# A change to a kernel

A Trainium2 kernel in Tile. Each change is traced through the code before it is run; then its result is given, and at the end why.

## The kernel

This version passes the check below. Parts that the changes do not touch are left out, as marked.

~~~python
import itertools
import math
from contextlib import ExitStack, nullcontext
import numpy as np
import concourse.bass as bass
import concourse.tile as tile
from concourse import mybir
from concourse.ap import dram_disjoint_views
from concourse.masks import make_identity
# ... lines 10 to 15 stand in the diff
OP = mybir.AluOpType
PSUM = bass.MemoryType.PSUM
DRAM = bass.MemoryType.DRAM
P = 128
M0, M1 = 64, 32
V = 3 * M1
F = M0 + V
NT = 3
GB = 6
NTAB = 4
AHEAD = 3
WT = 3
WN = 32
BW = 25
WP = 2
NBIN = 256
CAP = 512
DW = 24
GN = 500
GP = 512
# ... lines 36 to 41 stand in the diff
    return n + P
@with_exitstack
def gnn_kernel(ctx: ExitStack, tc: tile.TileContext, a: dict, out: bass.AP):
    nc = tc.nc
    x = a["x"]
    N = x.shape[0]
    ET = a["src"].shape[1]
    E = ET * P
    T1W = F + M1 + 3 * M0
    oC1, oS1, oB1 = 0, M1, M1 + F
    ROWS = -(-(N + P + 1) // P) * P
    const = ctx.enter_context(tc.tile_pool(name="const", bufs=1))
    dram = ctx.enter_context(tc.tile_pool(name="dram", bufs=1, space=DRAM))
    T1 = dram.tile([ROWS, T1W], F32, name="T1")
    T0 = dram.tile([N + DW, 5 * F], F32, name="T0s")
    NG = -(-N // GN)
    hT = dram.tile([NG, F, GP], F32, name="hT")
    hX = dram.tile([NG, 3, M0, GP], BF16, name="hX")
    hV = dram.tile([NG, 3, 2 * M1, GP], BF16, name="hV")
    xs = dram.tile([N, F], F32, name="xs")
    hs = dram.tile([N, F], F32, name="hs")
    msgs = dram.tile([E + CAP, F + 1], F32, name="msgs")
    agg = [dram.tile([ROWS, F], F32, name=f"wagg{j}") for j in range(2)]
    ident = const.tile([P, P], F32, name="ident")
    make_identity(nc, ident)
    zero = const.tile([P, 400], F32, name="zero")
# ... lines 68 to 72 left out
        for lo, hi, s in scales:
# ... lines 74 to 77 left out
    def index(pool, n):
        t = pool.tile([P, ET], I32, name=n + "_i")
        nc.sync.dma_start(t, a[n])
        return t
    def edge_attr(pool):
        t = pool.tile([P, ET, 4], F32, name="attr")
        nc.sync.dma_start(t, a["attr4"])
        return t
    def iota(name, pattern, base, step, dtype=F32, pool=const):
        t = pool.tile([P] + [c for _, c in pattern], dtype, name=name)
        nc.gpsimd.iota(t, pattern=pattern, base=base, channel_multiplier=step,
                       allow_small_or_imprecise_dtypes=True)
# ... lines 90 to 96 stand in the diff
    pair_i = const.tile([P, NP], I32, name="pair_i")
    nc.scalar.dma_start(pair_i, a["pairs"].to_broadcast([P, NP]))
# ... lines 99 to 104 stand in the diff
    start_f = const.tile([P, NBIN], F32, name="start_f")
    start_i = const.tile([1, NBIN], I32, name="start_i")
    def check(cp, cpp):
        nc.sync.dma_start(src_i, a["src"])
        dst_i = index(cp, "dst")
        src_f = cp.tile([P, ET], F32, name="src_f")
        nc.vector.tensor_copy(src_f, src_i)
        q_i = cp.tile([P, ET], I32, name="q_i")
        r = cp.tile([P, ET], F32, name="r")
        r2 = cp.tile([P, ET], F32, name="r2")
# ... lines 115 to 117 left out
        nc.vector.scalar_tensor_tensor(r, qb, -float(BW), src_f, op0=OP.mult, op1=OP.add)
        nc.vector.tensor_single_scalar(r2, r, 0.0, op=OP.is_lt)
        nc.vector.tensor_sub(qb, qb, r2)
        nc.vector.tensor_single_scalar(r2, r, float(BW), op=OP.is_ge)
        nc.vector.tensor_add(qb, qb, r2)
        nc.vector.tensor_copy(q_i, qb)
        EP = -(-ET // 8) * 8
# ... lines 125 to 128 left out
        for j, (op, v) in enumerate(((OP.arith_shift_right, 4), (OP.bitwise_and, 15))):
            nc.vector.tensor_single_scalar(dig, q_i, v, op=op)
            nc.vector.tensor_copy(digb[:, :ET], dig)
            o = cp.tile([P, EP // 8, 16, 8], BF16, name="dig0") if j == 0 else \
                cp.tile([P, 16, EP // 8, 8], BF16, name="dig1")
# ... lines 134 to 164 left out
        base_f = cp.tile([P, NW], F32, name="base_f")
        nc.vector.tensor_copy(base_f, base_i)
        pair_f = cp.tile([P, NP], F32, name="pair_f")
# ... lines 168 to 176 left out
        nc.vector.tensor_tensor(rel[:, :full].rearrange("p (w t) -> p w t", t=WT),
                                dst_f[:, :full].rearrange("p (w t) -> p w t", t=WT),
                                base_f[:, :ET // WT, None].to_broadcast([P, ET // WT, WT]), op=OP.subtract)
        if full < ET:
            nc.vector.tensor_scalar_sub(rel[:, full:], dst_f[:, full:], base_f[:, NW - 1:NW])
        nc.vector.tensor_tensor(r.rearrange("p (w t) -> p w t", t=WP), dst_f.rearrange("p (w t) -> p w t", t=WP),
                                pair_f[:, :, None].to_broadcast([P, NP, WP]), op=OP.subtract)
        bad = cp.tile([P, ET], F32, name="bad")
        nc.vector.tensor_single_scalar(bad, rel, 0.0, op=OP.is_lt)
        for v, lim, op in ((rel, WN - 1, OP.is_gt), (r, DW - 1, OP.is_gt), (r, 0, OP.is_lt)):
            nc.vector.scalar_tensor_tensor(bad, v, float(lim), bad, op0=op, op1=OP.add)
        nc.vector.scalar_tensor_tensor(bad, dst_f, float(N), bad, op0=OP.is_lt, op1=OP.mult)
        near = cp.tile([P, NW], F32, name="near")
# ... lines 190 to 228 stand in the diff
        for b, (c, rows) in enumerate(bl):
            nc.tensor.transpose(p[:w, c:c + rows], h[:rows, b, lo:hi], ident[:rows, :rows])
        t = pool.tile([w, 4 * P], F32, name=name)
        n = sum(bl[-1])
        nc.scalar.copy(t[:, :n], p[:w, :n])
# ... lines 234 to 243 stand in the diff
            if hi > lo and rows:
                d = rows_of(tab, r0 + lo * P, (hi - lo) * rows, rows)
                if store:
                    eng.dma_start(d, t[:rows, lo:hi])
                else:
                    eng.dma_start(t[:rows, lo:hi], d)
# ... lines 250 to 256 stand in the diff
            hi = min(lo + P, ROWS)
# ... lines 258 to 343 stand in the diff
            row = iota("row", [[0, 1]], 0, 1, pool=wp)
            upto = wp.tile([P, P], BF16, name="upto")
            every = wp.tile([P, P], F16, name="every")
            less = wp.tile([P, P], F32, name="less")
            nc.vector.tensor_scalar(less, lane, row, None, op0=OP.is_gt)
            nc.vector.scalar_tensor_tensor(upto, ident, float(OWN), less, op0=OP.mult, op1=OP.add)
            nc.gpsimd.memset(every, 1.0)
            off = wp.tile([P, 1], F32, name="off")
            nc.gpsimd.memset(off, -float(OWN))
            lo_i = wp.tile([P, NBIN], I32, name="lo_i")
            hi_i = wp.tile([P, NBIN], I32, name="hi_i")
# ... lines 355 to 357 left out
            lo_f = wp.tile([P, NBIN], F32, name="lo_f")
            hi_f = wp.tile([P, NBIN], F32, name="hi_f")
            nc.vector.tensor_copy(lo_f, lo_i)
            nc.vector.tensor_copy(hi_f, hi_i)
            seen = deep.tile([P, NBIN], F16, name="seen")
            nc.vector.scalar_tensor_tensor(seen, lo_f, row, hi_f, op0=OP.is_gt, op1=OP.add)
            views = dram_disjoint_views(msgs, NV)
            G = 2 * WP
# ... lines 366 to 376 stand in the diff
                                  .to_broadcast([DW, 5, nb]))
                wide[b] = dstb, attb
            def load(i):
                t0, nt = steps[i]
                if t0 % CB == 0:
# ... lines 382 to 390 stand in the diff
                made[i] = [tws]
            def sides(i):
                t0, nt = steps[i]
                dstb, attb = wide[t0 // CB]
                ds, hots = [], []
                for w in range(t0 // WP, (t0 + nt) // WP):
                    o = (w * WP % CB) * P
                    d = pool.tile([5 * DW, WP, P], F32, name="d", bufs=6)
                    nc.vector.scalar_tensor_tensor(d.rearrange("p t e -> p (t e)"), dstb[:, o:o + WP * P],
                                                   pairl[:5 * DW, w:w + 1], attb[:, o:o + WP * P],
                                                   op0=OP.is_equal, op1=OP.mult)
                    ds.append(d)
                for t in range(t0, t0 + nt):
                    hot = deep.tile([P, NBIN], BF16, name="hot")
                    nc.vector.tensor_scalar(hot, binb, qb[:, t:t + 1], None, op0=OP.is_equal)
                    before = state["seen"]
                    state["seen"] = deep.tile([P, NBIN], F16, name="seen")
                    nc.vector.tensor_tensor(state["seen"], before, hot, op=OP.add)
                    hots.append((before, hot))
                made[i] += [ds, hots]
# ... lines 411 to 435 stand in the diff
                for j in range(nt):
                    nc.gpsimd.indirect_dma_start(
                        out=views[(t0 + j) % NV][:, :], out_offset=bass.IndirectOffsetOnAxis(ap=pos_i[:, j:j + 1], axis=0),
                        in_=rec[:, j], in_offset=None)
            with tc.manual_schedule(engines={mybir.EngineType.PE, mybir.EngineType.DVE, mybir.EngineType.Activation}):
                n = len(steps)
                for i in range(3):
                    load(i)
                for i in range(n + 2):
                    if i + 3 < n:
                        load(i + 3)
                    if i < n:
# ... lines 448 to 453 stand in the diff
        with ExitStack() as s:
            wp = s.enter_context(tc.tile_pool(name="uw", bufs=1))
            pool = s.enter_context(tc.tile_pool(name="u", bufs=1))
            two = s.enter_context(tc.tile_pool(name="u2", bufs=2))
            recs = s.enter_context(tc.tile_pool(name="ur", bufs=3))
            wide = s.enter_context(tc.tile_pool(name="ux", bufs=2))
            prod = s.enter_context(tc.tile_pool(name="prod", bufs=4))
            pair = s.enter_context(tc.tile_pool(name="pair", bufs=5))
            pprod = s.enter_context(tc.tile_pool(name="pprod", bufs=2))
            py = s.enter_context(tc.tile_pool(name="py", bufs=2, space=PSUM))
            pu = s.enter_context(tc.tile_pool(name="pu", bufs=1, space=PSUM))
            pt = s.enter_context(tc.tile_pool(name="pt", bufs=2, space=PSUM))
            f0, f1 = 1.0 / math.sqrt(5120.0), 1.0 / 64.0
            def scaled(name, scale):
                t = weight(wp, name)
# ... lines 469 to 495 left out
            mv = wp.tile([P, 4, 2], F32, name="umv")
            nc.gpsimd.memset(mv, 0.0)
            eps = wp.tile([P, 1], F32, name="eps")
            nc.gpsimd.memset(eps, EPS)
            last = []
            quads = [(g, q) for g, (_, n) in enumerate(groups) for q in range(0, n // BW, 4)]
            got = {}
            def fetch(k):
# ... lines 504 to 508 left out
                for b in range(nq):
                    with tc.issue_after(last[-1]) if last else nullcontext():
                        at = nc.sync.value_load(start_i[0:1, b0 + b:b0 + b + 1], min_val=0, max_val=E)
                    last.append(nc.sync.dma_start(got[g, q][:, b], msgs[bass.ds(at, CAP), :]
                                                  .rearrange("(p i) f -> p i f", i=4)).ins)
            def sums(g, a):
                r0, n = groups[g]
                qs = [(q, min(4, n // BW - q)) for q in range(0, n // BW, 4)]
                hots, ags = [], []
                def ones(q, nq):
                    rl = two.tile([P, 4, 4], F32, name="rl")
                    nc.scalar.activation(rl[:, :nq], got[g, q][:, :nq, :, F], AF.Copy, scale=-1.0,
                                         bias=float(r0 + q * BW))
# ... lines 522 to 542 left out
                    p = pt.tile([P, 4 * P], F32, name="ptr")
# ... lines 544 to 565 left out
                        p = pt.tile([P, 4 * P], F32, name="ptr")
# ... lines 567 to 592 left out
            class Group:
# ... lines 594 to 613 left out
                    xb = self.early[c] = wide.tile([P, 2, 4 * P], F32, name="xb")
# ... lines 615 to 633 left out
                            pr = prod.tile([P, 3, 4 * P], F32, name="pr")
# ... lines 635 to 669 left out
                def back(self):
                    r0, n = self.r0, self.n
                    bl = blocks_of(n)
                    nb, most = len(bl), bl[0][1]
# ... lines 674 to 678 left out
                    xo = pool.tile([P, 4, F], F32, name="uxo")
# ... lines 680 to 682 left out
                    ps = {}
# ... lines 684 to 686 left out
                            p = ps[b] = pt.tile([P, 4 * P], F32, name="ptr")
# ... lines 688 to 694 left out
                    st = pool.tile([P, 4, 6], F32, name="st")
# ... lines 696 to 700 left out
                    sd = pool.tile([P, 4], F32, name="sd")
# ... lines 702 to 704 left out
                    rs = pool.tile([P, 4], F32, name="rs")
                    nc.vector.reciprocal(rs[:most, :nb], sd[:most, :nb])
                    nm = pool.tile([P, 2, 4], F32, name="unm")
                    for b in range(nb):
                        nc.scalar.activation(nm[:most, 0, b:b + 1], mv[:most, b, 0:1], AF.Copy,
                                             scale=rs[:most, b:b + 1])
                    nc.scalar.mul(nm[:most, 1, :nb], nm[:most, 0, :nb], -1.0)
                    h = pool.tile([P, 4, F], F32, name="uh")
                    for b, (_, rows) in enumerate(bl):
                        nc.scalar.activation(h[:rows, b], xo[:rows, b], AF.Relu,
                                             bias=nm[:rows, 1, b:b + 1], scale=rs[:rows, b:b + 1])
# ... lines 716 to 721 left out
                        p = pt.tile([P, 4 * P], F32, name="ptr")
# ... lines 723 to 729 left out
                    for b in range(nb + 1):
                        if b < nb:
                            c, rows = bl[b]
                            p = ps[b] = pt.tile([P, 4 * P], F32, name="ptr")
                            nc.tensor.matmul(p[:rows, 0:96], ts[0][:, c:c + rows], n0, start=True, stop=True)
                            nc.tensor.matmul(p[:rows, 96:384], ts[1][:, c:c + rows], n1, start=True, stop=True)
                        if b:
                            c, rows = bl[b - 1]
                            tt = pool.tile([P, T1W], F32, name="utt", bufs=2)
                            nc.scalar.copy(tt[:rows], ps.pop(b - 1)[:rows, :T1W])
                            nc.sync.dma_start(T1[r0 + c:r0 + c + rows, :], tt[:rows])
                        yield
            eng = mybir.EngineType
            with tc.manual_schedule(engines={eng.PE, eng.DVE, eng.Activation, eng.Pool}):
                R = len(plan)
                stream = [(g, kind, c) for g in range(len(groups)) for kind, c in plan]
# ... lines 746 to 751 stand in the diff
                    if grp.done():
                        backs.append(grp.back())
                        next(backs[-1])
                for k in range(3):
                    fetch(k)
                gs = {0: Group(0)}
                for _ in gs[0].sums:
# ... lines 759 to 764 stand in the diff
                        gs[rows[0][1]].repeat(rows.pop(0)[2])
                    while early and early[0][0] <= i + 2 and early[0][1] == g:
                        gs[g].ahead(early.pop(0)[2])
                    if r == 2:
                        while queue and queue[0][2] is not gs[g]:
                            pop()
                    for item in gs[g].first(kind, c):
                        queue.append((g, i + later[kind], gs[g], item))
# ... lines 773 to 775 left out
                    while queue and queue[0][1] <= i and queue[0][2].begun:
                        pop()
                    for _ in range((2, 2, 0, 1)[r % 4] if r >= 3 and g + 1 < len(groups) else 0):
                        next(gs[g + 1].sums, end)
                    for _ in range((1, 2, 0, 1)[r % 4]):
                        while backs and next(backs[0], end) is end:
                            backs.pop(0)
                    if r == R - 1 and g + 1 < len(groups):
                        for _ in gs[g + 1].sums:
# ... lines 785 to 791 stand in the diff
    def early(pool):
        e = {"blk": {}, "attr": {}, "pool": pool}
        K = GB * 16
        rad = e["rad"] = pool.tile([K + 1, GB * F], F32, name="wrad")
        for r in (slice(0, K), slice(K, K + 1)):
            nc.scalar.dma_start(rad[r], a["rad"][r])
        def piece(k, pool):
            t0 = k * CH * GB
            nt = min(CH * GB, ET - t0)
# ... lines 801 to 812 left out
    def windows(e):
        with ExitStack() as s:
# ... lines 815 to 818 left out
            pm = s.enter_context(tc.tile_pool(name="wpm", bufs=2, space=PSUM))
            pa = s.enter_context(tc.tile_pool(name="wpa", bufs=1, space=PSUM))
# ... lines 821 to 824 left out
            state = {}
# ... lines 826 to 835 left out
            def gate(u):
# ... lines 837 to 840 left out
                ps = []
# ... lines 842 to 848 left out
            def messages(u, ps):
# ... lines 850 to 866 left out
                tb = pool.tile([P, GB, 3, M0], F32, name="wtb")
# ... lines 868 to 926 left out
    def last():
        with tc.tile_pool(name="fw", bufs=1) as wp, tc.tile_pool(name="f", bufs=3) as pool, \
                tc.tile_pool(name="fp1", bufs=2, space=PSUM) as pt, tc.tile_pool(name="fp2", bufs=2, space=PSUM) as pm:
# ... lines 930 to 950 left out
    def general():
        with ExitStack() as gs:
            const = gs.enter_context(tc.tile_pool(name="gconst", bufs=1))
            keep = gs.enter_context(tc.tile_pool(name="gkeep", bufs=1))
            parts(const, keep)
    def parts(const, keep):
# ... lines 957 to 961 left out
        NG = -(-NB // 4)
        T0 = dram.tile([ROWS, T0W], F32, name="gT0")
        T1 = dram.tile([ROWS, T1W], F32, name="gT1")
        agg = [[dram.tile([ROWS, F], F32, name=f"agg{l}_{j}") for j in range(NTAB)] for l in range(2)]
        idx_i = {k: index(const, k) for k in ("src", "dst")}
        rowno = const.tile([P, 1], F32, name="rowno")
        nc.gpsimd.iota(rowno, pattern=[[0, 1]], base=N, channel_multiplier=1,
                       allow_small_or_imprecise_dtypes=True)
# ... lines 970 to 980 left out
        def norm_relu(pool, xt, dst, nb, rows):
            mv = pool.tile([P, 4, 2], F32, name="mv")
            st = pool.tile([P, 4, 6], F32, name="st")
            for b in range(nb):
                nc.vector.bn_stats(st[:rows, b], xt[:rows, b])
                nc.vector.bn_aggr(mv[:rows, b], st[:rows, b])
            sd = pool.tile([P, 4], F32, name="sd")
            nc.vector.tensor_scalar_add(sd[:rows, :nb], mv[:rows, :nb, 1], EPS)
            nc.scalar.activation(sd[:rows, :nb], sd[:rows, :nb], AF.Sqrt)
            rs = pool.tile([P, 4], F32, name="rs")
            nc.vector.reciprocal(rs[:rows, :nb], sd[:rows, :nb])
            nm = pool.tile([P, 4], F32, name="nm")
            nc.vector.scalar_tensor_tensor(nm[:rows, :nb], mv[:rows, :nb, 0], -1.0, rs[:rows, :nb],
                                           op0=OP.mult, op1=OP.mult)
            for b in range(nb):
                nc.scalar.activation(dst[:rows, b], xt[:rows, b], AF.Relu,
                                     bias=nm[:rows, b:b + 1], scale=rs[:rows, b:b + 1])
        def transposed(pool, psum, h, nb, rows, lo, hi, name, eng):
            p = psum.tile([P, 4 * P], F32, name="ptr")
# ... lines 1000 to 1011 left out
        with tc.tile_pool(name="pwp", bufs=1) as pwp:
# ... lines 1013 to 1019 left out
        groups = []
        for g in range(NG):
            r0 = g * 4 * P
# ... lines 1023 to 1029 left out
        for tab, w in ((T0, T0W), (T1, T1W)):
            for lo in range(N, ROWS, P):
                hi = min(lo + P, ROWS)
                for c in range(0, w, 400):
                    nc.scalar.dma_start(tab[lo:hi, c:min(c + 400, w)], zero[:hi - lo, :min(400, w - c)])
        with tc.tile_pool(name="a", bufs=2) as pool, tc.tile_pool(name="ap1", bufs=2, space=PSUM) as pt, \
                tc.tile_pool(name="ap2", bufs=2, space=PSUM) as pm:
            for g, r0, n, nb, rows in groups:
                xt = pool.tile([P, 4, F], F32, name="xt", bufs=3)
                nc.sync.dma_start(xt[:rows, :nb], rows_of(x, r0, n, rows))
                h = hh[g]
                norm_relu(pool, xt, h, nb, rows)
                nc.vector.tensor_add(xh[g][:rows], xt[:rows, :nb], h[:rows])
                s = transposed(pool, pt, h, nb, rows, 0, M0, "sT", "v")
                v = transposed(pool, pt, h, nb, rows, M0, F, "vT", "s")
                tt = pool.tile([P, 4, T0W], F32, name="tt")
                for b in range(nb):
                    c = slice(b * rows, (b + 1) * rows)
                    pp = pm.tile([P, 1024], F32, name="pp")
                    for lo, lhs, w in ((0, s, m0[:, 0:64]), (64, v, m1[:, 0:96]),
                                       (160, s, m0[:, 64:128]), (224, v, m1[:, 96:192]),
                                       (512, s, m0[:, 128:160]), (544, v, m1[:, 192:384])):
                        nc.tensor.matmul(pp[:rows, lo:lo + w.shape[1]], lhs[:, c], w, start=True, stop=True)
                    nc.vector.tensor_copy(tt[:rows, b, 0:oC0], pp[:rows, 0:oC0])
# ... lines 1054 to 1060 stand in the diff
            oC, oB = (oC0, oB0) if layer == 0 else (oC1, oB1)
            frm, to = ("dst", "src") if layer == 0 else ("src", "dst")
            cs, cv = (3, 0) if layer == 0 else (0, 1)
            with ExitStack() as s:
                once = s.enter_context(tc.tile_pool(name="once", bufs=1))
                attr = edge_attr(once)
                ixf = once.tile([P, ET], F32, name="ixf")
                nc.vector.tensor_copy(ixf, idx_i[to])
                sp = once.tile([P, ET], F32, name="sp")
                nc.vector.tensor_scalar(sp, ixf, -1.0, rowno, op0=OP.mult, op1=OP.add)
# ... lines 1071 to 1107 left out
                for u, (t0, nt) in enumerate(tiles):
# ... lines 1109 to 1113 left out
                    same = pool.tile([P, NT, P], F32, name="same")
# ... lines 1115 to 1132 left out
                    tb = pool.tile([P, NT, 3, M0], F32, name="tmpb")
# ... lines 1134 to 1167 left out
        with ExitStack() as s:
            wp = s.enter_context(tc.tile_pool(name="wp", bufs=1))
            pool = s.enter_context(tc.tile_pool(name="c", bufs=1))
            two = s.enter_context(tc.tile_pool(name="c2", bufs=2))
            prod = s.enter_context(tc.tile_pool(name="prod", bufs=6))
            py = s.enter_context(tc.tile_pool(name="py", bufs=4, space=PSUM))
            pu = s.enter_context(tc.tile_pool(name="pu", bufs=1, space=PSUM))
            pt = s.enter_context(tc.tile_pool(name="pt", bufs=2, space=PSUM))
            def big(name, shape, lo, hi, src, scale):
# ... lines 1177 to 1190 left out
            pick = wp.tile([V, V, M1], F32, name="pick")
            nc.vector.tensor_copy(pick, ident[:V, :V, None].to_broadcast([V, V, M1]))
            d0 = wp.tile([P, 2, M0], F32, name="d0")
            nc.vector.tensor_copy(d0, ident[:, None, M0:P].to_broadcast([P, 2, M0]))
            d1 = wp.tile([V, 3, 4, M1], F32, name="d1")
            for k in range(3):
                nc.vector.tensor_copy(d1[:, k], ident[:V, None, M1 * k:M1 * k + M1].to_broadcast([V, 4, M1]))
            s0 = wp.tile([P, 62 + P], F32, name="s0")
            nc.gpsimd.memset(s0, 0.0)
            for i in range(2):
                nc.gpsimd.memset(s0[64 * i:64 * i + 64, 62 + i:63 + i], 1.0)
            s1 = wp.tile([P, 92 + V], F32, name="s1")
            nc.gpsimd.memset(s1, 0.0)
# ... lines 1204 to 1210 stand in the diff
                h = hh[g]
                xan = pool.tile([P, 4, P], F32, name="xan")
                a1n = pool.tile([P, 4, V], F32, name="a1n")
                nc.scalar.copy(xan[:rows, :nb, 0:M0], h[:rows, :, 0:M0])
                nc.vector.tensor_add(xan[:rows, :nb, M0:P], A[:, :, 0:M0], B[:, :, 0:M0])
                nc.vector.tensor_add(a1n[:rows, :nb], A[:, :, M0:F], B[:, :, M0:F])
                xa = transposed(two, pt, xan, nb, rows, 0, P, "xa", "s")
                x1 = transposed(two, pt, h, nb, rows, M0, F, "x1", "s")
                a1 = transposed(pool, pt, a1n, nb, rows, 0, V, "a1", "s")
                def spread(where, name, pickd, src):
                    p = pt.tile([P, 4 * P], F32, name="ptr")
# ... lines 1222 to 1229 left out
            def products(sides, between):
# ... lines 1231 to 1255 left out
                for i, (w, rhs, after) in enumerate(steps):
# ... lines 1257 to 1259 left out
                    for other, o, sw in after:
                        pr = prod.tile([P, 4 * P], F32, name="pr")
# ... lines 1262 to 1275 left out
            def back(u0, u1, g, r0, n, nb, rows):
# ... lines 1277 to 1279 left out
                    p = pt.tile([P, 4 * P], F32, name="ptr")
# ... lines 1281 to 1284 left out
                sT = transposed(pool, pt, h, nb, rows, 0, M0, "sT", "s")
                vT = transposed(pool, pt, h, nb, rows, M0, F, "vT", "s")
                tt = pool.tile([P, 4, T1W], F32, name="tt")
                for b in range(nb):
                    c = slice(b * rows, (b + 1) * rows)
                    p = pt.tile([P, 4 * P], F32, name="ptr")
# ... lines 1291 to 1295 left out
            sides, rest = front(*groups[0]), lambda: None
            for i, g in enumerate(groups):
# ... lines 1298 to 1300 left out
                rest = lambda u=u, g=g: back(*u, *g)
# ... lines 1302 to 1306 left out
        with tc.tile_pool(name="f", bufs=3) as pool, tc.tile_pool(name="fp1", bufs=2, space=PSUM) as pt, \
                tc.tile_pool(name="fp2", bufs=2, space=PSUM) as pm:
            for g, r0, n, nb, rows in groups:
                A, B = load_agg(pool, 1, r0, n, nb, rows)
# ... lines 1311 to 1313 left out
                sT = transposed(pool, pt, h, nb, rows, 0, M0, "sT", "s")
                vT = transposed(pool, pt, h, nb, rows, M0, F, "vT", "s")
                for b in range(nb):
                    c = slice(b * rows, (b + 1) * rows)
                    p = pm.tile([P, F], F32, name="pl")
                    nc.tensor.matmul(p[:rows, 0:M0], sT[:, c], ls, start=True, stop=True)
                    nc.tensor.matmul(p[:rows, M0:F], vT[:, c], lv, start=True, stop=True)
# ... lines 1321 to 1330 stand in the diff
        with tc.tile_pool(name="early", bufs=1) as pool:
            e = early(pool)
            update()
            windows(e)
        last()
    with branch.Else():
        general()
def _layout(i):
    i = {k: np.asarray(v) for k, v in i.items()}
    n, e = i["x"].shape[0], i["src"].shape[0]
    nt = -(-e // P)
    perm = np.concatenate([np.arange(M0)] + [M0 + np.arange(M1) * 3 + k for k in range(3)])
    def padded(v, rows, fill):
        r = np.full((rows,) + v.shape[1:], fill, v.dtype)
        r[:len(v)] = v
        return r
    def diagonal(*blocks):
        r = []
        for w in blocks:
            m = np.zeros((3, w.shape[0], 3, w.shape[1]), w.dtype)
            for k in range(3):
                m[k, :, k] = w
            r.append(m.reshape(3 * w.shape[0], 3 * w.shape[1]))
        return np.concatenate(r, 1)
    L0 = {k[7:]: v for k, v in i.items() if k.startswith("L0_gnn_")}
    L1 = {k[7:]: v for k, v in i.items() if k.startswith("L1_gnn_")}
    o = {"x": i["x"][:, perm]}
    for k in ("src", "dst"):
# ... lines 1359 to 1365 stand in the diff
    nq = -(-nt // GB)
    e16 = padded(i["edge_attr_16"], nt * P, 0).reshape(nt, P, 16).transpose(1, 0, 2)
    full = np.zeros((P, nq * GB, 16), e16.dtype)
    full[:, :nt] = e16
    t16 = np.ones((GB * 16 + 1, nq, P), e16.dtype)
    t16[:-1] = full.reshape(P, nq, GB * 16).transpose(2, 1, 0)
    o["attr16"] = t16
    o["m0"] = np.concatenate([L0["wm000"][:, 0], L0["lm0"], L0["wm011"][:, 0]], 1)
    o["m1"] = diagonal(L0["wm101"][:, 0], L0["lm1"], L0["wm110"][:, 0])
    o["fs0"] = np.concatenate([L0["lm0"], L0["wm000"][:, 0], L0["wm011"][:, 0]], 1)
# ... lines 1376 to 1416 left out
~~~

## The check

Each version is built for the chip and then run in the instruction-level simulator with its race detector on. The run must end, and the outputs must be finite and agree with the reference within bounds. A version can fail by a data race, a semaphore race, a deadlock, NaN or inf, wrong values, a read of memory that it has not written, or a refusal by the build. The simulator fills memory that was never written with NaN and refuses most reads of bytes that still belong to an earlier tile. Tile gives a tile its slot at its first write; tiles of one tag take their slots in the order in which the code first writes them, while other ready work may be reordered; a deadlock over slots is found when the kernel is built. The race detector takes semaphore waits and drains, with what follows from them, as order. Queue order serves between TensorE's matmuls and transposes, except in the row-tile case below; on another engine it does not order a compute instruction's write after an earlier compute instruction's read, whatever the distance. It also counts as data races, when nothing orders them, two engines on one PSUM bank and 32-partition quadrant, reads included; two matmuls from different row tiles of one tiling mode into one bank and quadrant; and two Pool instructions in which different Q7 cores both read or both write the same 16 partitions, the cores being counted from each operand's start partition. A wait on an engine's compute instruction covers its earlier compute instructions. Most reads of SBUF or PSUM bytes last written under another tensor's name are refused, padding included.

## Change 1, to the kernel above

~~~diff
--- before.py
+++ after.py
@@ -10,6 +10,7 @@
 from concourse._compat import with_exitstack
 F32 = mybir.dt.float32
 I32 = mybir.dt.int32
+I16 = mybir.dt.int16
 BF16 = mybir.dt.bfloat16
 F16 = mybir.dt.float16
 AF = mybir.ActivationFunctionType
@@ -36,6 +37,7 @@
 OWN = 1 << 17
 NV = 16
 CH = 2
+SLACK = 96
 CW = 4
 EPS = 1e-5
 def pad_row(n):
@@ -90,7 +92,7 @@
         return t
     NW, NP = -(-ET // WT), -(-ET // WP)
     NB = N // BW
-    assert E + CAP < OWN
+    assert E + CAP < OWN and N + 2 * P < 1 << 15
     assert NB * BW == N and NB <= NBIN and ET % WP == 0 and GN % (4 * BW) == 0
     base_i = const.tile([P, NW], I32, name="base_i")
     nc.scalar.dma_start(base_i, a["heads"].to_broadcast([P, NW]))
@@ -99,6 +101,10 @@
     rel = const.tile([P, ET], F32, name="rel")
     lane = iota("lane", [[1, P]], 0, 0)
     fits_i = const.tile([1, 1], I32, name="fits_i")
+    def even(tiles):
+        return -(-N * tiles // ET)
+    def bounds(w, tiles):
+        return max(0, min(N - 1, even(tiles) * w - SLACK)), min(N - 1, even(tiles) * w + SLACK)
     src_i = const.tile([P, ET], I32, name="src_i")
     qb = const.tile([P, ET], F32, name="qb")
     pairl = const.tile([P, NP], F32, name="pairl")
@@ -190,39 +196,26 @@
         nc.vector.tensor_sub(near[:, :NW - 2], base_f[:, 2:], base_f[:, :NW - 2])
         nc.vector.tensor_single_scalar(near[:, :NW - 2], near[:, :NW - 2], float(WN), op=OP.is_lt)
         nc.vector.tensor_single_scalar(zb[:, :NB], counts[:, :NB], float(CAP), op=OP.is_gt)
-        tot = cp.tile([P, 3], F32, name="tot")
+        tot = cp.tile([P, 5], F32, name="tot")
+        for j, (v, n, t) in enumerate(((base_f, NW, WT), (pair_f, NP, WP))):
+            off = iota(f"off{j}", [[even(t), n]], 0, 0, pool=cp)
+            nc.vector.tensor_sub(off, v, off)
+            o2 = cp.tile([P, n], F32, name=f"offb{j}")
+            nc.vector.tensor_single_scalar(o2, off, float(SLACK), op=OP.is_gt)
+            nc.vector.scalar_tensor_tensor(off, off, -float(SLACK), o2, op0=OP.is_lt, op1=OP.add)
+            nc.vector.tensor_reduce(tot[:, 3 + j:4 + j], off, mybir.AxisListType.X, OP.add)
         nc.vector.tensor_reduce(tot[:, 0:1], bad, mybir.AxisListType.X, OP.add)
         nc.vector.tensor_reduce(tot[:, 1:2], near[:, :NW - 2], mybir.AxisListType.X, OP.add)
         nc.vector.tensor_reduce(tot[:, 2:3], zb[:, :NB], mybir.AxisListType.X, OP.add)
         one = cp.tile([P, 1], F32, name="one")
         nc.gpsimd.memset(one, 1.0)
-        fp = cpp.tile([1, 3], F32, name="fp", tag="small")
+        fp = cpp.tile([1, 5], F32, name="fp", tag="small")
         nc.tensor.matmul(fp, one, tot, start=True, stop=True)
         fs = cp.tile([1, 1], F32, name="fs")
         nc.vector.tensor_reduce(fs, fp, mybir.AxisListType.X, OP.add)
         nc.vector.tensor_single_scalar(fits_i, fs, 0.0, op=OP.is_equal)
     def rows_of(t, r0, n, rows):
         return t[r0:r0 + n].rearrange("(b p) f -> p b f", p=rows)
-    def norm_relu(pool, xt, dst, bl):
-        nb, most = len(bl), bl[0][1]
-        mv = pool.tile([P, 4, 2], F32, name="mv")
-        st = pool.tile([P, 4, 6], F32, name="st")
-        if bl[-1][1] < most:
-            nc.gpsimd.memset(mv[:, nb - 1], 0.0)
-        for b, (_, rows) in enumerate(bl):
-            nc.vector.bn_stats(st[:rows, b], xt[:rows, b])
-            nc.vector.bn_aggr(mv[:rows, b], st[:rows, b])
-        sd = pool.tile([P, 4], F32, name="sd")
-        nc.vector.tensor_scalar_add(sd[:most, :nb], mv[:most, :nb, 1], EPS)
-        nc.scalar.activation(sd[:most, :nb], sd[:most, :nb], AF.Sqrt)
-        rs = pool.tile([P, 4], F32, name="rs")
-        nc.vector.reciprocal(rs[:most, :nb], sd[:most, :nb])
-        nm = pool.tile([P, 4], F32, name="nm")
-        nc.vector.scalar_tensor_tensor(nm[:most, :nb], mv[:most, :nb, 0], -1.0, rs[:most, :nb],
-                                       op0=OP.mult, op1=OP.mult)
-        for b, (_, rows) in enumerate(bl):
-            nc.scalar.activation(dst[:rows, b], xt[:rows, b], AF.Relu,
-                                 bias=nm[:rows, b:b + 1], scale=rs[:rows, b:b + 1])
     def transposed(pool, psum, h, bl, lo, hi, name):
         p = psum.tile([P, 4 * P], F32, name="ptr")
         w = hi - lo
@@ -234,10 +227,10 @@
         return t
     def clear(tab):
         flat = tab.rearrange("(p r) f -> p (r f)", p=P)
-        w = flat.shape[1]
-        k = next(k for k in range(1, w) if w % k == 0 and w // k <= 400)
-        nc.sync.dma_start(flat.rearrange("p (k c) -> p k c", k=k),
-                          zero[:, None, :w // k].to_broadcast([P, k, w // k]))
+        for lo in range(0, flat.shape[1], 400):
+            hi = min(lo + 400, flat.shape[1])
+            nc.scalar.dma_start(flat[:, lo:hi], zero[:, :hi - lo])
+            yield
     def transfer(eng, tab, t, r0, n, store=False):
         f = n // P
         for lo, hi, rows in ((0, f, P), (f, f + 1, n - f * P)):
@@ -250,7 +243,7 @@
     def blocks_of(n):
         return [(c, min(P, n - c)) for c in range(0, n, P)]
     groups = [(r0, min(GN, N - r0)) for r0 in range(0, N, GN)]
-    def tables(wp, pool, pt, pm):
+    def zeros():
         for lo in range(0, 5 * F, 400):
             nc.scalar.dma_start(T0[N:N + DW, lo:lo + 400], zero[:DW, :400])
         for lo in range(N, ROWS, P):
@@ -258,86 +251,110 @@
             nc.scalar.dma_start(T1[lo:hi, :], zero[:hi - lo, :T1W])
         nc.scalar.dma_start(msgs[E:E + CAP, :].rearrange("(p i) f -> p i f", p=P),
                             zero[:, None, :F + 1].to_broadcast([P, 4, F + 1]))
+    def table_weights(wp):
         s0 = weight(wp, "fs0", [(0, 64, c8), (64, 160, c96)])
         v0 = weight(wp, "fv0", [(0, 96, c32), (96, 192, c96), (192, 384, i3 * c96)])
-        stage = []
-        for i in range(3):
-            t = wp.tile([P, 22 * F + M0], F32, name=f"tt{i}")
-            nc.gpsimd.memset(t, 0.0)
-            stage.append(t)
-        starts = list(range(0, N, 4 * P))
-        xts = {}
-        def load(g):
-            xts[g] = pool.tile([P, 4, F], F32, name="xt", bufs=6)
-            transfer(nc.sync, x, xts[g], starts[g], min(4 * P, N - starts[g]))
-        for g in range(min(5, len(starts))):
-            load(g)
-        for g, r0 in enumerate(starts):
-            if g + 5 < len(starts):
-                load(g + 5)
-            n = min(4 * P, N - r0)
-            bl = blocks_of(n)
-            xt = xts.pop(g)
-            h = pool.tile([P, 4, F], F32, name="h")
-            norm_relu(pool, xt, h, bl)
-            xo = pool.tile([P, 4, F], F32, name="xo")
-            for b, (_, rows) in enumerate(bl):
-                nc.gpsimd.tensor_tensor(xo[:rows, b], xt[:rows, b], h[:rows, b], op=OP.add)
-            transfer(nc.gpsimd, xs, xo, r0, n, store=True)
-            ps = pt.tile([P, 4 * P], F32, name="ptr")
-            pv = pt.tile([P, 4 * P], F32, name="ptr")
+        eps = wp.tile([P, 1], F32, name="teps")
+        nc.gpsimd.memset(eps, EPS)
+        mv = wp.tile([P, 4, 2], F32, name="tmv")
+        nc.gpsimd.memset(mv, 0.0)
+        return s0, v0, eps, mv
+    def table_load(pool, g):
+        r0, n = groups[g]
+        xt = pool.tile([P, 4, F], F32, name="xt", bufs=3)
+        transfer(nc.sync, x, xt, r0, n)
+        return xt
+    def table(g, xt, weights, tt, pool, pa):
+        s0, v0, eps, mv = weights
+        r0, n = groups[g]
+        bl = blocks_of(n)
+        nb, most = len(bl), bl[0][1]
+        st = pool.tile([P, 4, 6], F32, name="tst")
+        for b, (_, rows) in enumerate(bl):
+            nc.vector.bn_stats(st[:rows, b], xt[:rows, b])
+        for b, (_, rows) in enumerate(bl):
+            nc.vector.bn_aggr(mv[:rows, b], st[:rows, b])
+        yield
+        sd = pool.tile([P, 4], F32, name="tsd")
+        nc.scalar.activation(sd[:most, :nb], mv[:most, :nb, 1], AF.Sqrt, bias=eps[:most])
+        yield
+        rs = pool.tile([P, 4], F32, name="trs")
+        nc.vector.reciprocal(rs[:most, :nb], sd[:most, :nb])
+        nm = pool.tile([P, 4], F32, name="tnm")
+        nc.vector.scalar_tensor_tensor(nm[:most, :nb], mv[:most, :nb, 0], -1.0, rs[:most, :nb],
+                                       op0=OP.mult, op1=OP.mult)
+        yield
+        h = pool.tile([P, 4, F], F32, name="th")
+        for b, (_, rows) in enumerate(bl):
+            nc.scalar.activation(h[:rows, b], xt[:rows, b], AF.Relu, bias=nm[:rows, b:b + 1],
+                                 scale=rs[:rows, b:b + 1])
+        yield
+        xo = pool.tile([P, 4, F], F32, name="txo")
+        for lo, hi, rows in ((0, nb - 1, P), (nb - 1, nb, bl[-1][1])):
+            nc.vector.tensor_add(xo[:rows, lo:hi], xt[:rows, lo:hi], h[:rows, lo:hi])
+        side = []
+        for lo, hi, tab in ((0, M0, hX), (M0, F, hV)):
+            w, wq = hi - lo, tab.shape[2]
+            ps = pa.tile([P, 4 * P], F32, name="tptr")
             for b, (c, rows) in enumerate(bl):
-                nc.tensor.transpose(ps[:M0, c:c + rows], h[:rows, b, 0:M0], ident[:rows, :rows])
-                nc.tensor.transpose(pv[:V, c:c + rows], h[:rows, b, M0:F], ident[:rows, :rows])
-            s = pool.tile([M0, 4 * P], F32, name="sT")
-            v = pool.tile([V, 4 * P], F32, name="vT")
-            nc.vector.tensor_copy(s[:, :n], ps[:M0, :n])
-            nc.scalar.copy(v[:, :n], pv[:V, :n])
-            parts = [pool.tile([M0, 4 * P], BF16, name=f"s{j}") for j in range(3)]
-            rest = pool.tile([M0, 4 * P], F32, name="rest")
-            nc.scalar.copy(parts[0][:, :n], ps[:M0, :n])
-            nc.gpsimd.tensor_tensor(rest[:, :n], s[:, :n], parts[0][:, :n], op=OP.subtract)
-            nc.gpsimd.tensor_copy(parts[1][:, :n], rest[:, :n])
-            nc.gpsimd.tensor_tensor(parts[2][:, :n], rest[:, :n], parts[1][:, :n], op=OP.subtract)
-            vparts = [pool.tile([2 * M1, 4 * P], BF16, name=f"v{j}") for j in range(3)]
-            vrest = pool.tile([2 * M1, 4 * P], F32, name="vrest")
-            nc.scalar.copy(vparts[0][:, :n], pv[:2 * M1, :n])
-            nc.vector.tensor_tensor(vrest[:, :n], pv[:2 * M1, :n], vparts[0][:, :n], op=OP.subtract)
-            nc.scalar.copy(vparts[1][:, :n], vrest[:, :n])
-            nc.vector.tensor_tensor(vparts[2][:, :n], vrest[:, :n], vparts[1][:, :n], op=OP.subtract)
-            cut = min(GN - r0 % GN, n)
-            for lo, hi in ((0, cut), (cut, n)):
-                if hi > lo:
-                    q, c = divmod(r0 + lo, GN)
-                    nc.scalar.dma_start(hT[q, 0:M0, c:c + hi - lo], s[:, lo:hi])
-                    nc.scalar.dma_start(hT[q, M0:F, c:c + hi - lo], v[:, lo:hi])
-                    for j in range(3):
-                        nc.gpsimd.dma_start(hX[q, j, :, c:c + hi - lo], parts[j][:, lo:hi])
-                        nc.gpsimd.dma_start(hV[q, j, :, c:c + hi - lo], vparts[j][:, lo:hi])
-            tt = stage[g % 3]
-            tb = tt[:, :20 * F].rearrange("p (b j f) -> p b j f", b=4, j=5)
-            td = tt[:, 2 * F + M0:2 * F + M0 + 20 * F].rearrange("p (b c) -> p b c", b=4)
-            for b, (c, rows) in enumerate(bl):
-                pp = pm.tile([P, 1024], F32, name="pp")
-                nc.tensor.matmul(pp[:rows, 0:160], s[:, c:c + rows], s0, start=True, stop=True)
-                nc.tensor.matmul(pp[:rows, 512:896], v[:, c:c + rows], v0, start=True, stop=True)
-                nc.vector.tensor_copy(tb[:rows, b, 0:2, 0:M0], pp[:rows, 0:128].rearrange("p (j f) -> p j f", j=2))
-                nc.scalar.copy(td[:rows, b, 0:3 * 192].rearrange("p (k c) -> p k c", k=3)[:, :, 0:M1],
-                               pp[:rows, None, 128:160].to_broadcast([rows, 3, M1]))
-                nc.vector.tensor_copy(tb[:rows, b, 2:5, 0:M0],
-                                      pp[:rows, 704:896].rearrange("p (j f) -> p j f", j=3))
-                nc.scalar.copy(tb[:rows, b, 0:2, M0:F], pp[:rows, 512:704].rearrange("p (j f) -> p j f", j=2))
-            transfer(nc.sync, T0, tt[:, :20 * F].rearrange("p (b c) -> p b c", b=4), r0, n, store=True)
-        for t in agg:
-            clear(t)
+                nc.tensor.transpose(ps[:w, c:c + rows], h[:rows, b, lo:hi], ident[:rows, :rows])
+            yield
+            if lo == 0:
+                transfer(nc.scalar, xs, xo, r0, n, store=True)
+            t = pool.tile([w, 4 * P], F32, name=f"tT{lo}")
+            parts = pool.tile([wq, 3, 4 * P], BF16, name=f"tP{lo}")
+            nc.scalar.copy(t[:, :n], ps[:w, :n])
+            nc.scalar.copy(parts[:, 0, :n], ps[:wq, :n])
+            yield
+            nc.vector.tensor_tensor(ps[:wq, :n], ps[:wq, :n], parts[:, 0, :n], op=OP.subtract)
+            yield
+            nc.scalar.copy(parts[:, 1, :n], ps[:wq, :n])
+            yield
+            nc.vector.tensor_tensor(parts[:, 2, :n], ps[:wq, :n], parts[:, 1, :n], op=OP.subtract)
+            yield
+            nc.scalar.dma_start(hT[g, lo:hi, :n], t[:, :n])
+            nc.scalar.dma_start(tab[g, :, :, :n].rearrange("i u n -> u i n"), parts[:, :, :n])
+            side.append(t)
+        s, v = side
+        tb = tt[:, :20 * F].rearrange("p (b j f) -> p b j f", b=4, j=5)
+        td = tt[:, 2 * F + M0:2 * F + M0 + 20 * F].rearrange("p (b c) -> p b c", b=4)
+        for b, (c, rows) in enumerate(bl):
+            p0 = pa.tile([P, 4 * P], F32, name="tptr")
+            nc.tensor.matmul(p0[:rows, 0:160], s[:, c:c + rows], s0, start=True, stop=True)
+            p1 = pa.tile([P, 4 * P], F32, name="tptr")
+            nc.tensor.matmul(p1[:rows, 0:384], v[:, c:c + rows], v0, start=True, stop=True)
+            yield
+            nc.vector.tensor_copy(tb[:rows, b, 0:2, 0:M0], p0[:rows, 0:128].rearrange("p (j f) -> p j f", j=2))
+            nc.scalar.copy(td[:rows, b, 0:3 * 192].rearrange("p (k c) -> p k c", k=3)[:, :, 0:M1],
+                           p0[:rows, None, 128:160].to_broadcast([rows, 3, M1]))
+            nc.vector.tensor_copy(tb[:rows, b, 2:5, 0:M0], p1[:rows, 192:384].rearrange("p (j f) -> p j f", j=3))
+            nc.scalar.copy(tb[:rows, b, 0:2, M0:F], p1[:rows, 0:192].rearrange("p (j f) -> p j f", j=2))
+            yield
+        transfer(nc.scalar, T0, tt[:, :20 * F].rearrange("p (b c) -> p b c", b=4), r0, n, store=True)
     def scatter():
         with ExitStack() as s:
             wp = s.enter_context(tc.tile_pool(name="sw", bufs=1))
+            ta = s.enter_context(tc.tile_pool(name="sa", bufs=1))
             big = s.enter_context(tc.tile_pool(name="sb", bufs=2))
             pool = s.enter_context(tc.tile_pool(name="se", bufs=3))
             deep = s.enter_context(tc.tile_pool(name="sd", bufs=16))
-            pc = s.enter_context(tc.tile_pool(name="spc", bufs=4, space=PSUM))
-            pm = s.enter_context(tc.tile_pool(name="spm", bufs=2, space=PSUM))
+            pc = s.enter_context(tc.tile_pool(name="spc", bufs=3, space=PSUM))
+            pm = s.enter_context(tc.tile_pool(name="spm", bufs=3, space=PSUM))
+            pa = s.enter_context(tc.tile_pool(name="spa", bufs=2, space=PSUM))
+            weights = table_weights(wp)
+            stage = []
+            for i in range(2):
+                t = wp.tile([P, 22 * F + M0], F32, name=f"tt{i}")
+                nc.gpsimd.memset(t, 0.0)
+                stage.append(t)
+            xts = {g: table_load(ta, g) for g in range(1, 3)}
+            def nodes():
+                for g in range(1, len(groups)):
+                    yield from table(g, xts.pop(g), weights, stage[g % 2], ta, pa)
+                    if g + 2 < len(groups):
+                        xts[g + 2] = table_load(ta, g + 2)
+                    state["nodes"] = sum(groups[g])
+                state["nodes"] = N + DW
             bins = iota("bins", [[1, NBIN]], 0, 0, pool=wp)
             binb = wp.tile([P, NBIN], BF16, name="binb")
             nc.vector.tensor_copy(binb, bins)
@@ -366,11 +383,12 @@
             CB = 4 * G
             steps = [(t, min(G, ET - t)) for t in range(0, ET, G)]
             made, counted, wide = {}, {}, {}
-            state = {"seen": seen, "last": None}
+            state = {"seen": seen, "last": None, "nodes": groups[0][1]}
+            rest = nodes()
             def block(b):
                 t0 = b * CB
                 nb = min(CB, ET - t0) * P
-                dstb = big.tile([5 * DW, CB * P], I32, name="dstb")
+                dstb = big.tile([5 * DW, CB * P], I16, name="dstb")
                 nc.sync.dma_start(dstb[:, :nb], a["dstrow"][0:1, t0 * P:t0 * P + nb].to_broadcast([5 * DW, nb]))
                 attb = big.tile([5 * DW, CB * P], F32, name="attb")
                 nc.sync.dma_start(attb[:, :nb], a["attr5"][None, :, t0 * P:t0 * P + nb]
@@ -382,9 +400,12 @@
                     block(t0 // CB)
                 tws = []
                 for w in range(t0 // WP, (t0 + nt) // WP):
+                    lo, hi = bounds(w, WP)
+                    while state["nodes"] < hi + DW:
+                        next(rest, None)
                     tw = pool.tile([5 * DW, F], F32, name="tw", bufs=10)
                     with tc.issue_after(state["last"]) if state["last"] else nullcontext():
-                        at = nc.sync.value_load(pair_i[0:1, w:w + 1], min_val=0, max_val=N - 1)
+                        at = nc.sync.value_load(pair_i[0:1, w:w + 1], min_val=lo, max_val=hi)
                     state["last"] = nc.sync.dma_start(tw, T0[bass.ds(at, DW), :]
                                                       .rearrange("n (j f) -> (n j) f", j=5)).ins
                     tws.append(tw)
@@ -411,25 +432,26 @@
             def count(i):
                 t0, nt = steps[i]
                 tws, ds, hots = made.pop(i)
-                pr = pm.tile([P, G, 256], F32, name="pmsg")
-                ranks = []
+                prs, ranks = [], []
                 for j, (before, hot) in enumerate(hots):
                     if j % 2 == 0:
                         rank = pc.tile([P, 2, NBIN], F32, name="rank")
+                        prs.append(pm.tile([P, 2, 256], F32, name="pmsg"))
                     nc.tensor.matmul(rank[:, j % 2], every, before, start=True, stop=False)
                     nc.tensor.matmul(rank[:, j % 2], upto, hot, start=False, stop=True)
-                    nc.tensor.matmul(pr[:, j, :F], ds[j // WP][:, j % WP], tws[j // WP], start=True, stop=True)
+                    nc.tensor.matmul(prs[-1][:, j % 2, :F], ds[j // WP][:, j % WP], tws[j // WP], start=True, stop=True)
                     ranks.append(rank[:, j % 2])
-                counted[i] = pr, ranks
+                counted[i] = prs, ranks
             def send(i):
                 t0, nt = steps[i]
-                pr, ranks = counted.pop(i)
+                prs, ranks = counted.pop(i)
                 rec = pool.tile([P, G, F + 1], F32, name="rec", bufs=6)
                 pos = pool.tile([P, G], F32, name="pos", bufs=6)
                 junk = pool.tile([P, NBIN], BF16, name="junk")
                 for j, rank in enumerate(ranks):
                     nc.scalar.activation(junk, rank, AF.Relu, bias=off, accum_out=pos[:, j:j + 1])
-                nc.scalar.copy(rec[:, :nt, 0:F], pr[:, :nt, 0:F])
+                    if j % 2:
+                        nc.scalar.copy(rec[:, j - 1:j + 1, 0:F], prs[j // 2][:, :, 0:F])
                 pos_i = pool.tile([P, G], I32, name="pos_i", bufs=6)
                 nc.vector.tensor_copy(pos_i[:, :nt], pos[:, :nt])
                 nc.vector.tensor_copy(rec[:, :nt, F], src_i[:, t0:t0 + nt])
@@ -448,6 +470,8 @@
                         sides(i)
                     if 0 <= i - 1 < n:
                         count(i - 1)
+                    for _ in range(3 if i < 8 else 2):
+                        next(rest, None)
                     if 0 <= i - 2 < n:
                         send(i - 2)
     def update():
@@ -746,6 +770,7 @@
                 rows = [(i, g, c[1]) for i, (g, kind, c) in enumerate(stream) if kind == "v" and c[0] == 0]
                 early = list(rows)
                 queue, backs, end = [], [], object()
+                clears = itertools.chain(*(clear(t) for t in agg))
                 def pop():
                     _, _, grp, item = queue.pop(0)
                     grp.second(*item)
@@ -759,6 +784,8 @@
                     pass
                 for i, (g, kind, c) in enumerate(stream):
                     r = i % R
+                    if r % 8 == 6:
+                        next(clears, end)
                     if r == 3 and g + 1 < len(groups):
                         gs[g + 1] = Group(g + 1)
                     while rows and rows[0][0] <= i + 7 and rows[0][1] in gs:
@@ -785,7 +812,7 @@
                             pass
                 while queue:
                     pop()
-                for t in backs:
+                for t in backs + [clears]:
                     for _ in t:
                         pass
     tiles = [(t, min(NT, ET - t)) for t in range(0, ET, NT)]
@@ -1054,7 +1081,8 @@
                     nc.scalar.copy(tt[:rows, b, oC0:T0W], pp[:rows, 512:512 + T0W - oC0])
                 nc.sync.dma_start(rows_of(T0, r0, n, rows), tt[:rows, :nb])
             for j in range(NTAB):
-                clear(agg[0][j])
+                for _ in clear(agg[0][j]):
+                    pass
         tiles = [(t, min(NT, ET - t)) for t in range(0, ET, NT)]
         def edges(layer):
             tab, W = (T0, T0W) if layer == 0 else (T1, T1W)
@@ -1204,7 +1232,8 @@
             for i in range(4):
                 nc.gpsimd.memset(s1[32 * i:32 * i + 32, 92 + i:93 + i], 1.0)
             for j in range(NTAB):
-                clear(agg[1][j])
+                for _ in clear(agg[1][j]):
+                    pass
             def front(g, r0, n, nb, rows):
                 cols = nb * rows
                 A, B = load_agg(pool, 0, r0, n, nb, rows)
@@ -1321,10 +1350,14 @@
                     nc.vector.tensor_add(xh[g][:rows, b], xh[g][:rows, b], p[:rows])
                 nc.sync.dma_start(rows_of(out, r0, n, rows), xh[g][:rows])
     with tc.tile_pool(name="aw", bufs=1) as wp, tc.tile_pool(name="a", bufs=2) as pool, \
-            tc.tile_pool(name="ap1", bufs=2, space=PSUM) as pt, tc.tile_pool(name="ap2", bufs=2, space=PSUM) as pm:
+            tc.tile_pool(name="ap1", bufs=2, space=PSUM) as pt:
         with tc.tile_pool(name="chk", bufs=1) as cp, tc.tile_pool(name="chkp", bufs=1, space=PSUM) as cpp:
             check(cp, cpp)
-            tables(wp, pool, pt, pm)
+            zeros()
+            tt = wp.tile([P, 22 * F + M0], F32, name="tt")
+            nc.gpsimd.memset(tt, 0.0)
+            for _ in table(0, table_load(pool, 0), table_weights(wp), tt, pool, pt):
+                pass
     fits = nc.values_load(fits_i[0:1, 0:1], min_val=0, max_val=1)
     with tc.If(fits == 1) as branch:
         scatter()
@@ -1359,7 +1392,7 @@
         o[k] = padded(i[k], nt * P, pad_row(n)).reshape(nt, P).T
     o["heads"] = o["dst"][:1, ::WT]
     o["pairs"] = o["dst"][:1, ::WP]
-    o["dstrow"] = padded(i["dst"], nt * P, pad_row(n))[None]
+    o["dstrow"] = padded(i["dst"], nt * P, pad_row(n)).astype(np.int16)[None]
     a4 = padded(i["edge_attr_4"], nt * P, 0)
     o["attr5"] = np.concatenate([np.ones((1, nt * P), a4.dtype), a4[:, 3:4].T, a4[:, 0:3].T])
     o["attr4"] = padded(i["edge_attr_4"], nt * P, 0).reshape(nt, P, 4).transpose(1, 0, 2)
~~~

### Trace

1. Hunks in order.
- `I16`, `SLACK = 96`, a wider assert, helpers `even` and `bounds`.
- `check`: `tot` and `fp` grow to 5 columns; new `off0/1`, `offb0/1` in pool `chk`.
- The outer `norm_relu` is removed; `clear` becomes a generator on the scalar queue.
- `tables` splits into `zeros`, `table_weights`, `table_load` and the generator `table`, one per GN group, with PSUM tag `tptr` and an in-place PSUM subtract.
- `scatter`: pool `sa` (bufs 1); PSUM pools `spc` 3, `spm` 3, `spa` 2; `nodes()` for groups 1 onward; `dstb` in I16; `value_load` of `pair_i` bounded by `lo, hi`; `pmsg` becomes [P,2,256].
- `update`: `agg` is cleared in steps and drained at the end.
- The general path loops over `clear`.
- Top level: `table(0)` runs before the `If`; `dstrow` is int16.

2. PSUM in `scatter`. `rank` is 2×256×4 = 2 KiB, 3 banks. `pmsg` is 2 KiB, 3 banks. `tptr` is 2 KiB, 2 banks. The total is 8 of 8. At the top level `tptr` takes 2 banks where 6 stood before. The space fits.

3. Can `rank` or `pmsg` deadlock on 3 slots? With G = 4, `count` takes two of each. Trip i traces `count(i-1)` and then `send(i-2)`. `count(0)` takes slots a, b. `count(1)` takes c, and its second tile needs a, which `send(0)` frees. `send(0)` reads `rank` and `pmsg` on ScalarE and needs only `count(0)`, which is earlier on TensorE. Between them on ScalarE stand table steps such as `nc.scalar.copy(t[:, :n], ps[:w, :n])`. In `table` the transposes are followed by a `yield`, so their readers are traced one `next` later. Within one trip's `next(rest)` calls, the transposes are traced after `count(i-1)`, and the following `next` traces the ScalarE copy before `send(i-2)`.

4. That order is run by hand under `tc.manual_schedule(engines={PE, DVE, Activation})`, taking traced order as the order on each engine. For trip i ≥ 2:
- TensorE: `count(i-1)` j = 0, 1 (third slot), j = 2, 3 (needs a slot held by `count(i-2)`), then the table transposes.
- ScalarE: the table copy of `ps`, then the Relu reads of `send(i-2)`.
The copy waits on the transposes. The transposes stand behind j = 2 of `count(i-1)`. That matmul waits on the release of the first `rank` of `count(i-2)`. The release waits on `send(i-2)`, which stands behind the copy on ScalarE. This closes a cycle if one trip holds both a TensorE segment and the next segment. In the passing code `spc` had 4 slots and `spm` 2 whole-step tiles, two steps' worth, so `count(i-1)` never waited on `send(i-2)`.

5. Does such a trip occur? Segments of `table`, numbered by `next`:
- 1 stats, 2 sqrt, 3 reciprocal, 4 Relu.
- 5 `xo` and transposes (TensorE), 6 copies (ScalarE reads `ps`), 7 subtract, 8 copy, 9 subtract.
- 10 stores and second transposes (TensorE), 11 copies (ScalarE), 12, 13, 14.
- 15 stores and matmuls of b = 0 (TensorE), 16 copies (VectorE and ScalarE), and so on for b = 1 to 3.
With three `next` calls per trip and no forced advance: trip 0 runs 1–3, trip 1 runs 4–6, trip 2 runs 7–9, trip 3 runs 10–12.
- Trip 1: `count(0)` finds free slots and there is no send. It is clear.
- Trip 2: `count(1)` waits on `send(0)`. Ahead of `send(0)` on ScalarE is segment 8, which needs segment 7 on VectorE, which needs segments 5 and 6 of trip 1. It is clear.
- Trip 3: `count(2)`, then segment 10 on TensorE, segment 11 on ScalarE, then `send(1)`.
Slots at trip 3: `count(1)` holds c and a; b is freed by `send(0)`. `count(2)` j = 0 takes b; j = 2 needs c, freed only by `send(1)`. The cycle of step 4 is formed.

6. Can a forced advance in `load` shift the phase away from it? `while state["nodes"] < hi + DW: next(rest, None)` starts at 500 nodes. N ≤ 256×25 = 6400. The early loads reach w ≤ 13 by trip 3, so forcing needs `even(2)*13 + 96 + 24 > 500`, that is `even(2)` of 30 or more. N and ET are not printed. A forced advance runs to the end of a group and restarts the phase at segment 1 within some trip. Three-step trips then give again 1–3, 4–6, with segments 5 and 6 in one trip after a `count`. Two-step trips from segment 1 pair 5 with 6. From trip 8 unforced, after 24 calls, pairs alternate, and TensorE segments sit at both odd (5, 15) and even (10) positions, so one of them opens a pair whatever the phase. The pattern cannot be avoided across the groups.

7. What could dissolve the cycle? Only a scheduler that moves `send(i-2)` ahead of the table copy on ScalarE, or the transposes ahead of the blocked matmul on TensorE. The Trainium skill ("PSUM — Partial Sum Buffer") states that the ScalarE queue is strict FIFO and that matmuls start and complete in program order, so neither of these two moves happens at run time. How `manual_schedule` treats a blocked instruction at build time is a doubt that remains. The code's own staging (`count(i - 1)`, `send(i - 2)`) is written for traced order on these three engines. If ready work is still hoisted, there is no cycle.

8. Remaining places.
- `check`: `off` is written by `iota`, then updated in place on VectorE; all five `tot` columns are written before the matmul. Padded edges affect only lanes after the head edge of a tile, so `pairs` holds real values unless a tile is all padding.
- `table`: `mv` is memset once, so rows past 116 of the last block are defined. `xo` covers blocks 0 to nb−2 fully and the last to `rows`. If the last group had nb = 1, `xo[:P, 0:0]` would be empty; N is not printed.
- The PSUM subtract writes F32 and has one PSUM tensor input, which is legal. VectorE and ScalarE reads of `p0` and `p1` share a bank within one tile, which Tile serialises.
- `tptr` with 2 slots: `p0` and `p1` follow released `ps` tiles; `xt` has 3 slots with at most 3 live.
- `T0` reads: rows `lo` to `hi + DW` are stored by groups traced before the load, through the `while`. Rows N onward come from `zeros()`.
- `dstb` and `dstrow` are both int16, so the DMA does not cast.
- If the loop ended before `rest` was spent, groups would be missing, but the last loads have `hi = N - 1` and force `state["nodes"] = N + DW`.
- `clears` is drained before `windows` is traced.

9. Weighing. Space, dtypes and first writes close. The open fault is the slot cycle of steps 4 to 6: three `rank` and three `pmsg` slots for two steps of two tiles each, with a TensorE producer and its ScalarE consumer traced between `count(i-1)` and `send(i-2)`. Under traced order it is certain and would be met at build time, before any race on `T0`. The forecast is a deadlock, with the doubt that the scheduler may hoist ready work.

Verdict before the run: it deadlocks (chance of passing: 27 in 100).

### Result

The version deadlocked.

~~~text
DeadlockException: Deadlock detected!
Tile rank_881 (needed by I-883, InstMatmult from kernel.py::440) is waiting for a slot of tag 'rank' (without tag= or offset=, a tile's tag is its name) of pool 'spc' (bufs=3); all of that tag's slots are held by rank_788, rank_796, rank_873.
Tile tw_936 (needed by I-946, InstDMACopy from kernel.py::409) is waiting for a slot of tag 'tw' (without tag= or offset=, a tile's tag is its name) of pool 'se' (bufs=10); all of that tag's slots are held by tw_597, tw_608, tw_619, tw_669, tw_680, tw_746, tw_757, tw_831, tw_842, tw_925.
Tile dstb_1400 (needed by I-1401, InstDMACopy from kernel.py::392) is waiting for a slot of tag 'dstb' (without tag= or offset=, a tile's tag is its name) of pool 'sb' (bufs=2); all of that tag's slots are held by dstb_1015, dstb_665.
Tile attb_1402 (needed by I-1403, InstDMACopy from kernel.py::394) is waiting for a slot of tag 'attb' (without tag= or offset=, a tile's tag is its name) of pool 'sb' (bufs=2); all of that tag's slots are held by attb_1017, attb_667.
Tile xt_3279 (needed by I-3280, InstDMACopy from kernel.py::242) is waiting for a slot of tag 'xt' (without tag= or offset=, a tile's tag is its name) of pool 'sa' (bufs=3); all of that tag's slots are held by xt_1271, xt_2275, xt_508.
Tile xb_18704 (needed by I-18705, InstDMACopy from kernel.py::641) is waiting for a slot of tag 'xb' (without tag= or offset=, a tile's tag is its name) of pool 'ux' (bufs=2); all of that tag's slots are held by xb_18427, xb_18475.
If the tiles on a line above must be live at the same time, raise bufs= for their tag or give some of them another tag.
  line 1444, in kernel: with tile.TileContext(nc) as tc:
~~~

## Trying a fix

Steps 4 and 5 found this: `rank_881` is the second `rank` of `count(2)`; `rank_788` and `rank_796` are those of `count(1)`, `rank_873` the first of `count(2)`. The repair tried here traces `send(i - 2)` before that trip's `next(rest, None)`, since PSUM has no spare bank.

~~~diff
--- before.py
+++ after.py
@@ -471,8 +471,8 @@
                     if 0 <= i - 1 < n:
                         count(i - 1)
+                    if 0 <= i - 2 < n:
+                        send(i - 2)
                     for _ in range(3 if i < 8 else 2):
                         next(rest, None)
-                    if 0 <= i - 2 < n:
-                        send(i - 2)
     def update():
         with ExitStack() as s:
~~~

`send(i - 2)` now waits only on TensorE work traced earlier, so `count(i - 1)` gets its third and fourth tiles without the table copies. Advances forced in `load` stand before `count(i - 1)` and after `send(i - 3)`, which is also acyclic. Slot counts and banks stay as they were: two `tptr`, ten `tw`, three `xt`. The remaining doubt is a race or wrong value that the deadlock hid, since nothing has run yet. Chance of passing: 83 in 100.

The patched version passed the check.

The run confirms that tracing `send(i - 2)` before the `next` calls frees the slot, and that the check finds no second fault; it was not on a chip. The patch cures the fault: slot counts and every part of the change stay. It gives up table steps traced ahead of that trip's `send`. "waits only on TensorE work traced earlier" is too narrow: `rec` has `bufs=6`, so `send` also waits for earlier Pool scatters.

## Why change 1 failed

Under `manual_schedule` the traced order held on each listed engine, so the release of a slot must not stand behind work that depends on the instruction waiting for that slot. The rule comes from the code and the deadlock report. Before the change `spc` had four slots, two steps' worth, so `count(i - 1)` never waited on `send(i - 2)`.

On a chip. The build stops while the instructions are being ordered, so no program exists and nothing reaches a chip.

The trace in hindsight. One part of step 6 is false. A forced advance does not restart the phase at segment 1: the `next` call that ends a group and sets `state["nodes"]` runs on to the first `yield` of the next group, so the following call is segment 2. Three-step trips then give 2–4 and 5–7, and two-step trips pair 10 with 11, not 5 with 6, so the conclusion of the step still holds. Steps 4 and 5 decided the case, down to the trip. The result settles the doubt of step 7: the build did not hoist `send(1)` past the table copy. Step 6 rested on the unprinted N and ET, and the remark of step 8 on nb = 1 on the unprinted N. The patched version keeps those lines and passed, so the check finds no fault in them for these inputs.

To carry over. When a change cuts a pool's `bufs` below what two pipeline steps hold, or adds work inside a `manual_schedule` loop, find the instruction that frees the awaited slot. Check that neither it nor anything traced ahead of it on its engine depends, directly or through another engine, on the waiting instruction or on work queued behind it.
